# A change to a kernel

A Trainium2 kernel in raw Bass. Each change is traced through the code before it is run; then its result is given, and at the end why.

## The inputs

The reference program's inputs, by name, type and shape:

~~~text
x: float32 [8, 512, 256]
cond_1024: float32 [8, 256]
L0_cond_router_W: float32 [512, 8]
L0_cond_router_bias: float32 [8]
L0_cond_w1: float32 [256, 512]
L0_cond_w3: float32 [256, 512]
L0_cond_w2: float32 [512, 256]
L0_cond_W1e: float32 [8, 256, 256]
L0_cond_W2e: float32 [8, 256, 256]
L1_cond_Wxz: float32 [256, 256]
L1_cond_bxz: float32 [256]
L1_cond_Whz: float32 [256, 256]
L1_cond_bhz: float32 [256]
L1_cond_Wxr: float32 [256, 256]
L1_cond_bxr: float32 [256]
L1_cond_Whr: float32 [256, 256]
L1_cond_bhr: float32 [256]
L1_cond_Wxh: float32 [256, 256]
L1_cond_bxh: float32 [256]
L1_cond_Whh: float32 [256, 256]
L1_cond_bhh: float32 [256]
L1_cond_Whq: float32 [256, 256]
L1_cond_bhq: float32 [256]
~~~

## The kernel

This version passes the check below. Parts that the changes do not touch are left out, as marked.

~~~python
import concourse.bass as bass
from concourse import mybir
from contextlib import ExitStack
def moe_then_gru(nc, x, cond, router_w, router_b, w1, w3, w2, we1, we2,
                 wxz, bxz, whz, bhz, wxr, bxr, whr, bhr, wxh, bxh, whh, bhh, whq, bhq, out):
    F32 = mybir.dt.float32
    F32R = mybir.dt.float32r
    ALU = mybir.AluOpType
    ACT = mybir.ActivationFunctionType
    AX = mybir.AxisListType
    B, T, C = x.shape
    P = 128
    TS = P // B
    NT = T // TS
    KC = C // P
    HS = w1.shape[1]
    NE = we1.shape[0]
    HE = we1.shape[2]
    NSH = HS // P
    NUP = NSH + NE
    NDN = 1 + NE
    NG = 4
    GW = C // NG
    Q = 32
    NI = GW // Q
# ... lines 26 to 32 stand in the diff
    ctx = ExitStack()
    with ctx:
        def sb(name, shape, dtype=F32):
            return ctx.enter_context(nc.sbuf_tensor(name, shape, dtype))
        def sem(name):
            return ctx.enter_context(nc.semaphore(name))
        x_all = sb("x_all", [P, NT, C])
        xT_all = sb("xT_all", [P, NT, KC, P])
        cond_tok = sb("cond_tok", [P, C])
# ... lines 42 to 54 left out
        we2_sb = sb("we2_sb", [P, NE, HE // P, C])
# ... lines 56 to 59 left out
        bias_q = sb("bias_q", [P, C])
        ident = sb("ident", [P, P])
# ... lines 62 to 70 left out
        gates_all = sb("gates_all", [P, NT, NE])
        best = sb("best", [P, NT])
        den = sb("den", [P, NT])
# ... lines 74 to 85 stand in the diff
        w1_raw, w3_raw = (late_xT[:, KC * HS * (2 + i):KC * HS * (3 + i)].rearrange("p (k h) -> p k h", k=KC) for i in range(2))
        bias_h = late_xT[:, 0:NG * RW].rearrange("p (j c) -> p j c", j=NG)
        spent = gru_raw[:, :, :, :].rearrange("p r o c -> p (r o c)")
        xs = spent[:, 0:TS * RW].rearrange("p (t c) -> p t c", t=TS)
        spent = spent[:, TS * RW:]
        later_sig = spent[:, 0:NSH * PAIR].rearrange("p (u t) -> p u t", u=NSH)
        spent = spent[:, NSH * PAIR:]
        xproj = spent[:, 0:NG * RW].rearrange("p (j c) -> p j c", j=NG)
        y_out = spent[:, NG * RW + C:NG * RW + 2 * C]
# ... lines 95 to 109 left out
        up_ps = [ctx.enter_context(nc.psum_tensor(f"up_ps{i}", [P, 512], F32)) for i in range(2)]
        dn_ps = [ctx.enter_context(nc.psum_tensor(f"dn_ps{i}", [P, 512], F32)) for i in range(2)]
        misc = ctx.enter_context(nc.psum_tensor("misc", [P, 512], F32))
        aux = ctx.enter_context(nc.psum_tensor("aux", [P, 512], F32))
# ... lines 114 to 132 left out
        ld_late = [sem(f"ld_late{i}") for i in range(2)]
# ... lines 134 to 146 left out
        dn_done = sem("dn_done")
        acc_done = sem("acc_done")
        x1T_done = sem("x1T_done")
        x1T_ready = [sem(f"x1T_ready{i}") for i in range(2)]
        xp_done = sem("xp_done")
        xp_ready = sem("xp_ready")
# ... lines 153 to 180 left out
        x1_biased = sem("x1_biased")
        last_kept = sem("last_kept")
        y_ready = sem("y_ready")
        out_stored = sem("out_stored")
        EARLY = 4
        WEIGHTS = [(0, "x", 0), (2, "x", 1), (4, "x", 2), (1, "h", 0), (3, "h", 1), (5, "h", 2), (6, "q", 0)]
# ... lines 187 to 202 left out
        def evacuate(m):
# ... lines 204 to 209 left out
            _, part, gate = WEIGHTS[i]
            s = WSCALE[part][gate]
            if part == "x":
                return wxT[:, :, :, COLS[gate]], src[:, 0:KC * C].rearrange("p (k j n) -> p k j n", k=KC, j=NG), s
            if part == "h":
                return whT[:, gate, :, :].rearrange("p k c -> p (k c)"), src[:, 0:KC * C], s
            return wqT[:, :, :].rearrange("p k c -> p (k c)"), src[:, 0:KC * C], s
        def sig(p):
            return first_sig if p == 0 else later_sig
        UNITS = [~0, ~1, ~2, ~3] + list(range(NE))
# ... lines 220 to 291 stand in the diff
        def stages(n):
            return 0 <= n < NT, 0 <= n + 1 < NT, 0 <= n - 1 < NT
        def x1_bank(t):
            return misc if t % 2 == 0 else aux
        def last_bank(h):
            return misc if h else aux
# ... lines 298 to 302 left out
        def _(sp):
            def load_x(i, tiles):
                for n in range(tiles.start, tiles.stop):
                    sp.dma_start(x_all[:, n, :], x[:, n * TS:(n + 1) * TS, :]).then_inc(ld_x[i], 16)
            def load_gru(r):
                sp.dma_start(raw[r][:, :, :], gru_w[r].rearrange("(o p) c -> p o c", p=P)).then_inc(ld_gru, 16)
            load_x(0, slice(0, 2))
            sp.dma_start(w1_raw, w1.rearrange("(k p) h -> p k h", p=P)).then_inc(ld_w13[0], 16)
            sp.dma_start(w3_raw, w3.rearrange("(k p) h -> p k h", p=P)).then_inc(ld_w13[1], 16)
            sp.dma_start(we1_raw[:, 0:FEW], we1[0:FEW].rearrange("e (k p) h -> p e k h", p=P)).then_inc(ld_we1[0], 16)
            load_x(1, slice(2, EARLY))
            sp.dma_start(rw_sb[:, :, :], router_w.rearrange("(k p) e -> p k e", p=P)).then_inc(ld_router, 16)
            sp.dma_start(cond_tok[:, :], cond.rearrange("b (a c) -> b a c", a=1).to_broadcast([B, TS, C])).then_inc(ld_router, 16)
            sp.dma_start(rbias[:, :], router_b.rearrange("(a e) -> a e", a=1).to_broadcast([P, NE])).then_inc(ld_router, 16)
            sp.dma_start(w2_sb[:, :, :], w2.rearrange("(k p) c -> p k c", p=P)).then_inc(ld_w2, 16)
            sp.dma_start(we1_raw[:, FEW:], we1[FEW:].rearrange("e (k p) h -> p e k h", p=P)).then_inc(ld_we1[1], 16)
            for r, _, _ in WEIGHTS:
                load_gru(r)
            sp.dma_start(we2_sb[:, 0:FEW], we2[0:FEW].rearrange("e (k p) c -> p e k c", p=P)).then_inc(ld_we2[0], 16)
            sp.dma_start(we2_sb[:, FEW:], we2[FEW:].rearrange("e (k p) c -> p e k c", p=P)).then_inc(ld_we2[1], 16)
            sp.wait_ge(consts_ready, 1)
            for j in range(NG):
                sp.dma_start(h0_rows[Q * j:Q * j + B, :, :], cond[:, GW * j:GW * (j + 1)].rearrange("b (i q) -> b i q", i=NI)).then_inc(ld_h0, 16)
            for gate in range(GATES):
                for dst, src in ((bias_rows, gate_bx[gate]), (bias_h, gate_bh[gate])):
                    sp.dma_start(dst[:, :, COLS[gate]], src.rearrange("(a j n) -> a j n", a=1, j=NG)
                                 .to_broadcast([P, NG, GW])).then_inc(ld_bias, 16)
            sp.dma_start(bias_q[:, :], bhq.rearrange("(a c) -> a c", a=1).to_broadcast([P, C])).then_inc(ld_bias, 16)
            def load_late(t):
                for j in range(NG):
                    for b in range(2):
                        for k in range(KC):
# ... lines 335 to 341 stand in the diff
                groups = slice(q * NG // PIECES, (q + 1) * NG // PIECES)
                sp.wait_ge(xp_ready, PIECES * t + q + 1)
                sp.dma_start(by_group[groups, :, :].rearrange("j p c -> p j c"), xproj[:, groups, :]).then_inc(xp_stored[q], 16)
            def gate_rows(q, half, done):
                for j in range(q * NG // PIECES, (q + 1) * NG // PIECES):
                    src = by_group[j, :, :].rearrange("(b t) c -> b t c", b=B)[:, half * HALF:(half + 1) * HALF, :]
                    sp.dma_start(xs[Q * j:Q * j + B, half * HALF:(half + 1) * HALF, :], src).then_inc(done, 16)
            for q in range(PIECES):
                store_inputs(0, q)
            sp.wait_ge(xs_zeroed, 1)
            for q in range(PIECES):
                sp.wait_ge(xp_stored[q], 16)
# ... lines 354 to 356 left out
            sp.wait_ge(shared_ready, NSH)
            sp.wait_ge(we1_split, NE)
            def store_out(t):
                sp.wait_ge(y_ready, t + 1)
                sp.dma_start(out[:, t * TS:(t + 1) * TS, :], y_out[:, :]).then_inc(out_stored, 16)
            def store_last():
                for h in range(2):
                    cols = slice(h * P, (h + 1) * P)
# ... lines 365 to 391 left out
        def _(pool):
# ... lines 393 to 411 left out
        def _(act):
            def take(m):
                act.wait_ge(tr_done, m + 1)
                dst, src, s = evacuate(m)
                act.activation(dst, src, ACT.Copy, scale=s).then_inc(tr_act, 1)
# ... lines 417 to 423 left out
            def consume_up(p, place):
                u, ps = UNITS[place], up_ps[place % 2]
                act.wait_ge(up_done, len(UNITS) * p + place + 1)
# ... lines 427 to 437 stand in the diff
                    act.wait_ge(up_done, len(UNITS) * (p - 1))
                elif p == 0:
                    act.wait_ge(tr_act, 1)
                else:
                    act.wait_ge(tr_dve, 1)
                act.activation(x_high[:, p % 2, :, :, :].rearrange("p n k t -> p (n k t)"),
                               pair_xT(p), ACT.Copy).then_inc(x_high_ready, 1)
            def split_w13():
                for half in range(2):
                    cols = slice(half * HS // 2, (half + 1) * HS // 2)
                    for i, (raw_w, high) in enumerate(((w1_raw, w1_high), (w3_raw, w3_high))):
                        act.wait_ge(ld_w13[i], 16)
                        act.activation(high[:, :, cols], raw_w[:, :, cols], ACT.Copy).then_inc(w13_high_ready, 1)
            def split_we1(e):
                act.wait_ge(ld_we1[e >= FEW], 16)
                act.activation(we1_high[:, e, :, :], we1_raw[:, e, :, :], ACT.Copy).then_inc(we1_high_ready, 1)
            def seed_r(n, s):
# ... lines 455 to 458 left out
                act.activation(r_ps, xs[:, s, 0:GW], ACT.Copy).then_inc(seeded_r, 1)
            def seed_zc(n, s):
# ... lines 461 to 464 left out
                act.activation(zc_bank[:, 0:2 * GW], xs[:, s, GW:RW], ACT.Copy).then_inc(seeded_zc, 1)
            def keep_states(t):
# ... lines 467 to 469 left out
                act.activation(yst[:, :, :].rearrange("p i (b t) -> p i b t", b=B),
                               hist[:, :, :, :, 1].rearrange("p t i b -> p i b t"), ACT.Copy).then_inc(yst_ready, 1)
            def keep_all_but_last():
                act.wait_ge(hT_ready, NI * TS * NT)
                act.wait_ge(y_done, NT - 1)
                act.activation(yst_by_sequence[:, :, :, 0:TS - 1],
# ... lines 476 to 482 stand in the diff
            consume_up(0, 0)
            consume_up(0, 1)
            take(2)
            split_we1(0)
            consume_up(0, 2)
            split_we1(1)
            consume_up(0, 3)
            split_we1(2)
            score_tanh(0, slice(0, EARLY))
            for e in range(NE):
                if e + 3 < NE:
                    split_we1(e + 3)
                consume_up(0, NSH + e)
# ... lines 496 to 505 stand in the diff
            def body(n, scan, proj, outs):
                for s in range(TS):
                    p, r = place_of(n, s)
                    last = s + 1 == TS
                    after = (n, s + 1) if scan and not last else (n + 1, 0) if proj and last else None
                    if scan:
# ... lines 512 to 523 left out
                    if scan:
                        act.wait_ge(tz_ready, TS * n + s + 1)
                        act.activation(a_row[:, :, :], t_z[:, :, :], ACT.Copy, bias=0.5, scale=-0.5).then_inc(a_ready, 1)
# ... lines 527 to 537 left out
                    if after:
                        seed_zc(*after)
                    if 0 <= p < NPAIR and r in UP_ACT2:
# ... lines 541 to 548 stand in the diff
            chain = [0]
            def link(ins):
# ... lines 551 to 557 left out
            def take(m):
                dve.wait_ge(tr_done, m + 1)
                dst, src, s = evacuate(m)
                dve.tensor_scalar(dst, src, s, None, ALU.mult).then_inc(tr_dve, 1)
# ... lines 562 to 565 left out
            def add_base(i, tiles):
                dve.wait_ge(logits_done, i + 1)
                dve.tensor_tensor(logits[:, tiles, :], misc[:, 0:(tiles.stop - tiles.start) * NE].rearrange("p (n e) -> p n e", e=NE),
                                  over_tiles(rbase[:, :], tiles), ALU.add).then_inc(logits_ready, 1)
# ... lines 570 to 603 left out
            def shared_silu(p, u):
                dve.wait_ge(sig_done, NSH * p + u + 1)
                dve.scalar_tensor_tensor(sig(p)[:, u, :], sig(p)[:, u, :], 1.0, up_ps[u % 2][:, 0:PAIR], ALU.add, ALU.mult)\
                   .then_inc(silu_done, 1)
            def shared_hidden(p, u):
                dve.wait_ge(silu_done, NSH * p + u + 1)
                dve.tensor_tensor(hid[:, u, :], sig(p)[:, u, :], up_ps[u % 2][:, PAIR:2 * PAIR], ALU.mult).then_inc(shared_ready, 1)
# ... lines 611 to 618 left out
            def split_w13():
                for half in range(2):
                    cols = slice(half * HS // 2, (half + 1) * HS // 2)
                    for i, (low, raw_w, high) in enumerate(((w1_low, w1_raw, w1_high), (w3_low, w3_raw, w3_high))):
                        dve.wait_ge(w13_high_ready, 2 * half + i + 1)
                        dve.tensor_tensor(low[:, :, cols], raw_w[:, :, cols], high[:, :, cols].bitcast(F32), ALU.subtract).then_inc(w13_split, 1)
# ... lines 625 to 628 left out
            def accumulate(t, g):
                dve.wait_ge(dn_done, turn(t, g) + 1)
                if g > 0:
# ... lines 632 to 640 stand in the diff
                    dve.wait_ge(xp_stored[q], 16 * t)
                elif q == 0:
                    dve.wait_ge(bias_ready, GATES)
# ... lines 644 to 661 stand in the diff
                    dve.tensor_copy(yst_by_sequence[:, i, :, TS - 1], hist[:, TS - 1, i, :, 1]).then_inc(last_kept, 1)
                dve.wait_ge(x1_biased, NT)
                dve.wait_ge(out_stored, 16 * (NT - 1))
# ... lines 665 to 671 stand in the diff
            def late_xT(t):
                dve.wait_ge(ld_late[t % 2], 16 * LATE_LOADS * ((t - EARLY) // 2 + 1))
                dve.transpose(xT_all[:, place_xT(t), :, :].rearrange("p k t -> p (k t)"),
                              x_blocks[:, t % 2, :, :].rearrange("p k t -> p (k t)")).then_inc(late_xT_ready, 1)
            split_x(0)
            split_w13()
            shared(0, 0)
            take(1)
            shared(0, 1)
# ... lines 681 to 683 left out
            shared(0, 3)
            dve.wait_ge(logits_done, 1)
            link(dve.tensor_copy(rbase[:, :], misc[:, NT * NE:(NT + 1) * NE]))
            add_base(0, slice(0, EARLY))
            split_we1(2)
            ops = route(slice(0, EARLY))
            for op in ops[:len(ops) // 2]:
                op()
# ... lines 692 to 705 stand in the diff
                    dve.wait_ge(ld_h0, 16 * NG)
                    link(dve.transpose(h0T[:, :, :].rearrange("p i q -> p (i q)"), h0_rows[:, :, :].rearrange("p i q -> p (i q)")))
                    for i in range(NI):
                        dve.tensor_copy(hist[:, TS - 1, i, :, 1], h0T[:, i, 0:B]).then_inc(hT_ready, 1)
# ... lines 710 to 738 stand in the diff
                    g = NI * (TS * n + s)
                    p, r = place_of(n, s)
                    if scan:
# ... lines 742 to 744 left out
                        for i in range(NI):
                            dve.wait_ge(trT_done, g + i + 1)
                            dve.scalar_tensor_tensor(rhT[:, i, :], t_rT[:, i, 0:B], 1.0, old[:, i, :], ALU.add, ALU.mult)\
                               .then_inc(rhT_ready, 1)
                        dve.wait_ge(a_ready, TS * n + s + 1)
                        dve.transpose(factors[:, :, :, 1].rearrange("p i q -> p (i q)"), a_row[:, :, :].rearrange("p i q -> p (i q)"))\
# ... lines 751 to 756 stand in the diff
                    if scan:
                        dve.wait_ge(aT_done, TS * n + s + 1)
                        dve.scalar_tensor_tensor(terms[:, :, 0:B, 1], factors[:, :, 0:B, 1], 1.0, old, ALU.subtract, ALU.mult)
# ... lines 760 to 762 left out
                        for i in range(NI):
                            dve.wait_ge(thT_done, g + i + 1)
                            dve.tensor_tensor_scan(hist[:, s, i, :, :].rearrange("p b e -> p (b e)"),
# ... lines 766 to 780 stand in the diff
                        late_xT(2 * p + 2 + LATE_XT2[r])
                    if 0 < p + 1 < NPAIR and r == X_LOW2:
                        split_x(p + 1)
            iterations(body)
            finish_last()
        @block.tensor
        def _(pe):
            pe.wait_ge(ident_ready, 1)
            pe.wait_ge(consts_ready, 1)
            def warm(count):
                for _ in range(count):
                    pe.matmul(aux[:, 0:P], zeros[:, :], zeros[:, :], start=True, stop=True).then_inc(warmed, 1)
            def transposes(m):
# ... lines 794 to 802 left out
                else:
                    r, part, _ = WEIGHTS[i]
# ... lines 805 to 827 left out
            def product(ps, col, cols, lhsT, rhs, first, last):
                for j in reversed(range(NG)):
                    done = pe.matmul(ps[Q * j:Q * (j + 1), col:col + cols], lhsT[:, Q * j:Q * (j + 1)], rhs,
                                     start=first, stop=last, tile_position=(0, Q * j), skip_group_check=True)
                return done
            def up(p, m):
                place, half, k, product3 = m // UP_MM, m % UP_MM // (3 * KC), m % (3 * KC) // 3, m % 3
                u = UNITS[place]
                if p == 0 and place < NSH and m % (3 * KC) == 0:
                    pe.wait_ge(w13_split, 2 * (place // 2) + half + 1)
                if m % UP_MM == 0:
                    if place == 0:
                        pe.wait_ge(x_split, p + 1)
                    if p == 0 and u >= 0:
                        pe.wait_ge(we1_split, u + 1)
                    if place < 2:
                        if p > 0:
                            pe.wait_ge(gelu_ready, NE * p - 1 + place)
                    elif place < 2 + NSH:
                        pe.wait_ge(shared_ready, NSH * p + place - 1)
                    else:
                        pe.wait_ge(gelu_ready, NE * p + place - NSH - 1)
                low_w, low_x = product3 == 2, product3 == 1
                if u < 0:
                    w = ((w1_low if low_w else w1_high) if half == 0 else (w3_low if low_w else w3_high))[:, k, ~u * P:(~u + 1) * P]
                else:
                    w = (we1_low if low_w else we1_high)[:, u, k, half * P:(half + 1) * P]
                done = pe.matmul(up_ps[place % 2][:, half * PAIR:(half + 1) * PAIR], w, (x_low if low_x else x_high)[:, p % 2, :, k, :],
                                 start=(m % UP_MM == 0), stop=(m % (3 * KC) == 3 * KC - 1), skip_group_check=True)
                if m % UP_MM == UP_MM - 1:
                    done.then_inc(up_done, 1)
            def full_product(ps, cols, lhsT, rhs, first, last):
                return pe.matmul(ps[:, 0:cols], lhsT, rhs, start=first, stop=last, skip_group_check=True)
# ... lines 861 to 872 stand in the diff
                        pe.wait_ge(ld_we2[g > FEW], 16)
                    if g > 0 and t % 2 == 0:
                        pe.wait_ge(gelu_ready, NE * (t // 2) + g)
                if g == 0:
                    if t % 2 == 0 and begin == 0:
# ... lines 878 to 888 stand in the diff
            def transpose_x1(t):
                pe.wait_ge(acc_done, turn(t, NGR - 1) + 1)
                if t < 2:
                    pe.wait_ge(logits_ready, 1)
                if t >= EARLY - 2 and t % 2 == 0 and t + 2 < NT:
                    pe.wait_ge(logits_ready, t // 2 + 1)
# ... lines 895 to 906 stand in the diff
                if full:
                    done = full_product(dn_ps[q], PCOLS, x1T[:, t % 2, k, :], rhs, k == 0, k == KC - 1)
                else:
                    done = product(dn_ps[q], 0, PCOLS, x1T[:, t % 2, k, :], rhs, k == 0, k == KC - 1)
                if k == KC - 1:
                    done.then_inc(xp_done, 1)
            def tile_logits(t, k):
                if k == 0:
                    pe.wait_ge(late_xT_ready, t - EARLY + 1)
                done = product(misc, t % 2 * NE, NE, xT_all[:, place_xT(t), k, :], rw_sb[:, k, :], k == 0, k == KC - 1)
                if t % 2 == 1 and k == KC - 1:
                    done.then_inc(logits_done, 1)
            def output(t, i):
                if i == 0:
# ... lines 921 to 927 stand in the diff
                    done.then_inc(y_done, 1)
            def last_output():
                pe.wait_ge(y_ready, NT - 1)
                pe.wait_ge(yst_ready, NT)
                for h in range(2):
                    for i in range(NI):
                        pe.wait_ge(last_kept, i + 1)
                        done = product(last_bank(h), 0, P, yst[:, i, :], wqT[:, i, h * P:(h + 1) * P], i == 0, i == NI - 1)
                    done.then_inc(y_done, 1)
            def fill_up(p, r, scan):
# ... lines 938 to 963 stand in the diff
            def gate_product(ps, gate, lhsT, k):
                for j in reversed(range(NG)):
                    done = pe.matmul(ps[Q * j:Q * j + B, :], lhsT[:, k, :], whT[:, gate, k, j * GW:(j + 1) * GW], start=False,
                                     stop=(k == NI - 1), tile_position=(0, Q * j), skip_group_check=True)
                return done
            def keep_busy():
                pe.wait_ge(gelu_ready, NE * NPAIR - 1)
                product(up_ps[0], 0, PAIR, zeros, w2_sb[:, 0, 0:PAIR], True, True).then_inc(kept_busy, 1)
            def unit(p, place):
                for m in range(UP_MM * place, UP_MM * (place + 1)):
                    up(p, m)
            def whole_down(t, g):
                for k in range(chunks_of(g)):
                    down(t, g, k, full=True)
# ... lines 978 to 980 left out
            for place in range(NSH):
                unit(0, place)
                if place == 1:
                    transposes(1)
                    transposes(2)
            early_logits()
# ... lines 987 to 1002 stand in the diff
            for m in range(UP_MM // 2, UP_MM):
                up(1, m)
            for q in range(PIECES):
                for k in range(KC):
# ... lines 1007 to 1021 stand in the diff
                    g = NI * (TS * n + s)
                    p, r = place_of(n, s)
                    if scan:
                        if (n, s) == (0, 0):
                            pe.wait_ge(seeded_r, 1)
                        for k in range(NI):
                            pe.wait_ge(hT_ready, g + k + 1)
                            done = gate_product(r_ps, 0, hT, k)
                        done.then_inc(r_done, 1)
                        pe.wait_ge(seeded_zc, TS * n + s + 1)
                        for k in range(NI):
                            done = gate_product(z_ps, 1, hT, k)
                        done.then_inc(z_done, 1)
                    fill_up(p, r, scan)
                    if scan:
                        for k in range(NI):
# ... lines 1038 to 1040 left out
                            done = gate_product(c_ps, 2, rhT, k)
# ... lines 1042 to 1049 left out
def kernel(**inputs):
# ... lines 1051 to 1055 left out
    for name in _INS:
        a = np.ascontiguousarray(inputs[name])
        arrays[f"in_{name}"] = a
        args.append(nc.dram_tensor(f"in_{name}", a.shape, mybir.dt.from_np(a.dtype), kind="ExternalInput").ap())
    args.append(nc.dram_tensor("out_0", arrays["in_x"].shape, mybir.dt.float32, kind="ExternalOutput").ap())
# ... lines 1061 to 1063 left out
~~~

## The check

Each version is built for the chip and then run in the instruction-level simulator with its race detector on. The run must end, and the outputs must be finite and agree with the reference within bounds. A version can fail by a data race, a semaphore race, a deadlock, NaN or inf, wrong values, a read of memory that it has not written, or a refusal by the build. The simulator fills memory that was never written with NaN and refuses most reads of bytes that still belong to an earlier tile.

## Change 1, to the kernel above

~~~diff
--- before.py
+++ after.py
@@ -26,7 +26,7 @@
     GATES = 3
     RW = GATES * GW
     PAIR = 2 * P
-    HRING = 3
+    XRING = NT // 2
     TOP_K = 2
     SHARE = 1.0 / (1 + TOP_K)
     HALF = TS // 2
@@ -74,12 +74,12 @@
         rden = sb("rden", [P, NT])
         okay = sb("okay", [P, NT])
         hid = sb("hid", [P, NSH, PAIR])
-        hid_e = sb("hid_e", [P, HRING, HE // P, PAIR])
         x_high = sb("x_high", [P, 2, 2, KC, P], F32R)
         x_low = sb("x_low", [P, 2, 2, KC, P], F32R)
         x1T = sb("x1T", [P, 2, KC, P])
         late_x = x_all[:, NT // 2:, :].rearrange("p n c -> p (n c)")
         we1_raw = late_x.rearrange("p (e k h) -> p e k h", e=NE, k=KC)
+        hid_e = late_x.rearrange("p (e k t) -> p e k t", e=NE, k=HE // P)
         first_sig = x_all[:, NT // 2 - 4:NT // 2, :].rearrange("p n c -> p (n c)").rearrange("p (u t) -> p u t", u=NSH)
         late_xT = xT_all[:, NT // 2:, :, :].rearrange("p n k t -> p (n k t)")
         x_blocks = xT_all[:, 8:10, :, :]
@@ -220,72 +220,72 @@
         NGR = 1 + NE
         UP_MM = 2 * KC * 3
         SPAN = 2 * TS
-        FIRST_STEP = 6
+        FIRST_STEP = 7
         FIRST_R = SPAN - FIRST_STEP - TS
         NPAIR = NT // 2
         PIECES = 2
         PCOLS = GATES * C // PIECES
-        PROJ1 = {2: (-2, 0, 0), 3: (-2, 0, 1), 4: (-2, 1, 0), 5: (-2, 1, 1), 8: (-1, 0, 0), 9: (-1, 0, 1), 10: (-1, 1, 0), 11: (-1, 1, 1)}
-        X1_2 = {1: -2, 7: -1}
-        OUT2 = {2: -4, 22: -3}
-        DOWN1 = range(12, SPAN)
-        DOWN2 = (15, 28, 31)
-        LAST_DOWN2 = {0: -2, 6: -1}
-        UP1 = [3 if r in (0, 1, 6, 7) else 0 for r in range(SPAN)]
-        UP2 = [0 if r in OUT2 or r in DOWN2 or r in LAST_DOWN2 else 3 if r in X1_2 else 6 if r in (8, 10, 13, 14, 16, 18, 19, 20, 23, 24, 25) else 5
-               for r in range(SPAN)]
-        GAP1, UP_GAP2, begin = [], [], 0
-        for r in range(SPAN):
-            middle = begin + UP1[r]
-            end = middle + UP2[r]
-            GAP1.append(range(begin, middle))
-            UP_GAP2.append(range(middle, end))
+        PROJ1 = {2: (-2, 0, 0), 3: (-2, 0, 1), 4: (-2, 1, 0), 5: (-2, 1, 1), 18: (-1, 0, 0), 19: (-1, 0, 1), 20: (-1, 1, 0), 21: (-1, 1, 1)}
+        X1_2 = {1: -2, 17: -1}
+        OUT2 = {2: -4, 18: -3}
+        LAST_DOWN2 = {0: -2, 16: -1}
+        UP_ORDER = [SPAN - 1] + [r for r in range(SPAN - 1) if r not in OUT2 and r not in LAST_DOWN2]
+        SIX_UPS = (4, 12, 14, 20, 22, 24, 26, 28)
+        UP_GAP2, begin = {}, 0
+        for r in UP_ORDER:
+            end = begin + (3 if r in X1_2 else 6 if r in SIX_UPS else 5)
+            UP_GAP2[r] = range(begin, end)
             begin = end
         assert begin == len(UNITS) * UP_MM
         def chunks_of(g):
             return NSH if g == 0 else HE // P
         def in_slots(kind, i, tile, count):
             return [(kind, i, tile, part, 0, 2) for part in range(count)]
-        HALVES = [(g, tile, k, h) for g in range(NGR - 1) for tile in range(2) for k in range(chunks_of(g)) for h in range(2)]
+        FIRST_HALVES = [(0, k, h) for k in range(chunks_of(0)) for h in range(2)]
+        NEXT_HALVES = [(g, k, h) for g in range(1, NGR - 1) for k in range(chunks_of(g)) for h in range(2)]
         DOWNS1 = {r: [] for r in range(SPAN)}
         GAP2 = {r: [] for r in range(SPAN)}
-        at = 0
-        for r in DOWN1:
-            for slots, size in ((DOWNS1, 3), (GAP2, 4 if r in DOWN2 else 0)):
-                halves = HALVES[at:at + size]
-                at += size
-                for g, tile, k in dict.fromkeys(half[:3] for half in halves):
-                    taken = [half[3] for half in halves if half[:3] == (g, tile, k)]
-                    slots[r].append(("down", g, tile, k, taken[0], taken[-1] + 1))
-        assert at == len(HALVES)
+        def place_downs(r, tile, halves):
+            for g, k in dict.fromkeys(half[:2] for half in halves):
+                taken = [half[2] for half in halves if half[:2] == (g, k)]
+                DOWNS1[r].append(("down", g, tile, k, taken[0], taken[-1] + 1))
+        for base, here in ((22, 0), (6, -1)):
+            for i in range(10):
+                place_downs(base + i, here, NEXT_HALVES[3 * i:3 * i + 3])
+        for early, here, later in ((15, 0, 0), (SPAN - 1, -1, 1)):
+            place_downs(early, later, FIRST_HALVES[0:2])
+            for i in range(2):
+                place_downs((early + 1 + i) % SPAN, here, FIRST_HALVES[3 * i + 2:3 * i + 5])
         for r, tile in OUT2.items():
             GAP2[r] = in_slots("out", 0, tile, NI)
         for r, tile in LAST_DOWN2.items():
             GAP2[r] = in_slots("down", NE, tile, HE // P)
-        ADD2 = {0: [(NE, -2)], 6: [(NE, -1)], 14: [(0, 0)], 15: [(0, 1)], 17: [(1, 0)], 18: [(1, 1)], 19: [(2, 0)], 21: [(2, 1)], 23: [(3, 0)],
-                24: [(3, 1)], 25: [(4, 0)], 26: [(4, 1)], 27: [(5, 0)], 28: [(5, 1)], 29: [(6, 0)], 30: [(6, 1)], 31: [(7, 0), (7, 1)]}
-        UP_ACT2 = {3: 0, 6: 1, 8: 2, 10: 3, 13: 4, 15: 5, 18: 6, 20: 7, 23: 8, 25: 9, 27: 10, 31: 11}
-        X1_EVEN2, X1_ODD2 = 1, 7
-        SILU1 = {4: 0, 7: 1, 9: 2, 12: 3}
-        HIDDEN2 = {4: 0, 7: 1, 9: 2, 12: 3}
-        HEAD_UNITS = [u for r, u in SILU1.items() if r < FIRST_R]
-        BIAS2 = {3: (0, -2), 5: (1, -2), 10: (0, -1), 11: (1, -1)}
-        FINISH2 = {2: -4, 22: -3}
-        BIASED1 = {3: -3, 23: -2}
-        X_HIGH2, X_LOW2 = 14, 16
-        LATE_XT2 = {8: 0, 13: 1}
-        LOGITS2 = {11: (0, 0), 12: (0, 1), 15: (1, 0), 17: (1, 1)}
-        BASE1, TANH1 = 18, 19
-        ROUTE_AHEAD1 = [r for r in range(20, SPAN) if r != 23]
-        ROUTE1 = [0, 1, 2, 5, 6, 8, 10, 11, 13, 14, 15, 16, 17]
+        ADD2 = {0: [(8, -2)], 1: [(0, -1)], 7: [(1, -1)], 8: [(2, -1)], 9: [(3, -1)], 11: [(4, -1)], 12: [(5, -1)], 13: [(6, -1)], 15: [(7, -1)],
+                16: [(8, -1)], 17: [(0, 0)], 23: [(1, 0)], 24: [(2, 0)], 25: [(3, 0)], 27: [(4, 0)], 28: [(5, 0)], 29: [(6, 0)], 31: [(7, 0)]}
+        UP_ACT2 = {3: 0, 6: 1, 8: 2, 10: 3, 13: 4, 15: 5, 20: 6, 22: 7, 24: 8, 26: 9, 28: 10, 31: 11}
+        SILU1 = {4: 0, 7: 1, 9: 2, 11: 3}
+        HIDDEN1 = {5: 0, 8: 1, 10: 2, 12: 3}
+        BIAS2 = {3: (0, -2), 5: (1, -2), 19: (0, -1), 21: (1, -1)}
+        FINISH2 = {2: -4, 18: -3}
+        BIASED1 = {3: -3, 19: -2}
+        LATE_XT2 = {14: 0, 20: 1}
+        X_HIGH2, X_LOW2 = 21, 22
+        LOGITS2 = {15: (0, 0), 19: (0, 1), 21: (1, 0), 23: (1, 1)}
+        BASE1, TANH1 = 24, 25
+        ROUTE_AHEAD1 = [r for r in range(26, SPAN) for _ in range(2)]
+        ROUTE1 = [0, 1, 2, 6, 13, 14, 15, 16, 17, 18, 20, 21]
         LATE_LOADS = NG * 2 * KC + 1
         def place_xT(t):
             return t if t < EARLY else EARLY + t % 4
         def pair_xT(p):
             at = place_xT(2 * p)
             return xT_all[:, at:at + 2, :, :].rearrange("p n k t -> p (n k t)")
+        def x_of(t):
+            return x_all[:, t % XRING, :]
         def turn(t, g):
-            return 2 * (NGR * (t // 2) + g) + t % 2
+            return NGR * t + g
+        def down_bank(g):
+            return dn_ps[0] if g % 2 == 1 or g == NE else dn_ps[1]
         def place_of(n, s):
             sp = s + TS * ((n + 1) % 2)
             return (n + 1) // 2 + (sp >= FIRST_STEP), (sp - FIRST_STEP) % SPAN
@@ -335,7 +335,7 @@
                             src = x[b::2, t * TS:(t + 1) * TS, k * P + Q * j:k * P + Q * (j + 1)].rearrange("i t c -> t i c")
                             sp.dma_start(x_blocks[Q * j + TS * b:Q * j + TS * (b + 1), t % 2, k, :]
                                          .rearrange("t (i c) -> t i c", i=NG), src).then_inc(ld_late[t % 2], 16)
-                sp.dma_start(x_all[:, t, :], x[:, t * TS:(t + 1) * TS, :]).then_inc(ld_late[t % 2], 16)
+                sp.dma_start(x_of(t), x[:, t * TS:(t + 1) * TS, :]).then_inc(ld_late[t % 2], 16)
             load_late(EARLY)
             load_late(EARLY + 1)
             def store_inputs(t, q):
@@ -427,11 +427,9 @@
                 if u < 0:
                     act.activation(sig(p)[:, ~u, :], ps[:, 0:PAIR], ACT.Tanh, scale=0.5).then_inc(sig_done, 1)
                 else:
-                    if u >= HRING:
-                        act.wait_ge(dn_done, turn(2 * p + 1, u - HRING + 1) + 1)
-                    elif p > 0:
-                        act.wait_ge(dn_done, turn(2 * p - 1, (u - NE) % HRING + NE - HRING + 1) + 1)
-                    act.activation(hid_e[:, u % HRING, :, :].rearrange("p k t -> p (k t)"), ps[:, 0:2 * PAIR], ACT.Gelu)\
+                    if p > 0:
+                        act.wait_ge(dn_done, turn(2 * p - 1, u + 1) + 1)
+                    act.activation(hid_e[:, u, :, :].rearrange("p k t -> p (k t)"), ps[:, 0:2 * PAIR], ACT.Gelu)\
                        .then_inc(gelu_ready, 1)
             def split_x(p):
                 if p > 1:
@@ -476,7 +474,7 @@
                                hist[:, 0:TS - 1, :, :, 1].rearrange("p t i b -> p i b t"), ACT.Copy).then_inc(yst_ready, 1)
             def copy_x1T(t):
                 act.wait_ge(x1T_done, t + 1)
-                act.activation(x1T[:, t % 2, :, :].rearrange("p k t -> p (k t)"), x1_bank(t)[:, 0:C], ACT.Copy).then_inc(x1T_ready[1], 1)
+                act.activation(x1T[:, t % 2, :, :].rearrange("p k t -> p (k t)"), x1_bank(t)[:, 0:C], ACT.Copy).then_inc(x1T_ready[t % 2], 1)
             take(0)
             split_x(0)
             split_w13()
@@ -496,10 +494,10 @@
                 take_round(e)
                 if e == NE - 2:
                     split_x(1)
-            for u in HEAD_UNITS:
-                if u == 2:
-                    copy_x1T(1)
-                consume_up(1, u)
+            copy_x1T(0)
+            for r, u in UP_ACT2.items():
+                if r < FIRST_R:
+                    consume_up(1, u)
             act.wait_ge(xs_first, 16 * NG)
             seed_r(0, 0)
             seed_zc(0, 0)
@@ -541,8 +539,8 @@
                         consume_up(p, UP_ACT2[r])
                     if 0 < p + 1 < NPAIR and r == X_HIGH2:
                         split_x(p + 1)
-                    if 0 < p <= NPAIR and r == X1_ODD2:
-                        copy_x1T(2 * p - 1)
+                    if 0 < p <= NPAIR and r in X1_2:
+                        copy_x1T(2 * p + X1_2[r])
             iterations(body)
         @block.vector
         def _(dve):
@@ -632,9 +630,8 @@
                     dve.wait_ge(acc_done, turn(t, g - 1) + 1)
                 if g == 1 and t % 2 == 0:
                     dve.wait_ge(gates_ready, max(t // 2, 1))
-                dve.scalar_tensor_tensor(x_all[:, t, :], dn_ps[t % 2][:, 0:C],
-                                         0.5 * SHARE if g == 0 else gates_all[:, t, g - 1:g],
-                                         x_all[:, t, :], ALU.mult, ALU.add).then_inc(acc_done, 1)
+                dve.scalar_tensor_tensor(x_of(t), down_bank(g)[:, 0:C], 0.5 * SHARE if g == 0 else gates_all[:, t, g - 1:g],
+                                         x_of(t), ALU.mult, ALU.add).then_inc(acc_done, 1)
             def add_bias(t, q):
                 dve.wait_ge(xp_done, PIECES * t + q + 1)
                 if t > 0:
@@ -644,18 +641,15 @@
                 cols = slice(q * PCOLS, (q + 1) * PCOLS)
                 dve.tensor_tensor(xproj[:, :, :].rearrange("p j c -> p (j c)")[:, cols], dn_ps[q][:, 0:PCOLS],
                                   bias_rows[:, :, :].rearrange("p j c -> p (j c)")[:, cols], ALU.add).then_inc(xp_ready, 1)
-            def copy_x1T(t):
-                dve.wait_ge(x1T_done, t + 1)
-                dve.tensor_copy(x1T[:, t % 2, :, :].rearrange("p k t -> p (k t)"), x1_bank(t)[:, 0:C]).then_inc(x1T_ready[0], 1)
             def add_output_bias(t):
                 dve.wait_ge(x1T_done, t + 1)
-                dve.tensor_tensor(x_all[:, t, :], x_all[:, t, :], bias_q[:, :], ALU.add).then_inc(x1_biased, 1)
+                dve.tensor_tensor(x_of(t), x_of(t), bias_q[:, :], ALU.add).then_inc(x1_biased, 1)
             def finish_out(t):
                 dve.wait_ge(y_done, t + 1)
                 dve.wait_ge(x1_biased, t + 1)
                 if t > 0:
                     dve.wait_ge(out_stored, 16 * t)
-                dve.tensor_tensor(y_out[:, :], aux[:, 0:C], x_all[:, t, :], ALU.add).then_inc(y_ready, 1)
+                dve.tensor_tensor(y_out[:, :], aux[:, 0:C], x_of(t), ALU.add).then_inc(y_ready, 1)
             def finish_last():
                 for i in range(NI):
                     dve.wait_ge(hT_ready, NI * TS * NT + i + 1)
@@ -665,7 +659,7 @@
                 for h in range(2):
                     cols = slice(h * P, (h + 1) * P)
                     dve.wait_ge(y_done, NT + h)
-                    dve.tensor_tensor(y_out[:, cols], last_bank(h)[:, 0:P], x_all[:, NT - 1, cols], ALU.add).then_inc(y_ready, 1)
+                    dve.tensor_tensor(y_out[:, cols], last_bank(h)[:, 0:P], x_of(NT - 1)[:, cols], ALU.add).then_inc(y_ready, 1)
             def shared(p, u):
                 shared_silu(p, u)
                 shared_hidden(p, u)
@@ -692,14 +686,12 @@
             accumulate(0, 0)
             for op in ops[len(ops) // 2:]:
                 op()
-            accumulate(1, 0)
             split_we1(3)
             for e in range(2, NE):
                 if e + 2 < NE:
                     split_we1(e + 2)
                 take_round(e)
                 accumulate(0, e - 1)
-                accumulate(1, e - 1)
                 if e == 4:
                     gate_biases()
                 if e == 5:
@@ -710,29 +702,32 @@
                 if e == NE - 2:
                     split_x(1)
             accumulate(0, NE - 1)
-            accumulate(1, NE - 1)
             accumulate(0, NE)
-            copy_x1T(0)
-            shared(1, 0)
+            accumulate(1, 0)
+            shared_silu(1, 0)
             for q in range(PIECES):
                 add_bias(0, q)
-            accumulate(1, NE)
-            for u in HEAD_UNITS[1:]:
-                shared(1, u)
-            late_xT(EARLY)
+            shared_hidden(1, 0)
+            shared_silu(1, 1)
+            shared_hidden(1, 1)
+            for g in range(1, NGR):
+                if [r for r in range(FIRST_R) if (g, -1) in ADD2.get(r, ())]:
+                    accumulate(1, g)
             def late_routing(p, r):
                 if r == BASE1 and EARLY <= 2 * p + 2 < NT:
                     add_base(p, slice(2 * p + 2, 2 * p + 4))
                 if r in ROUTE_AHEAD1:
-                    first_tile, at = 2 * p + 2, ROUTE_AHEAD1.index(r)
+                    first_tile, places, before = 2 * p + 2, ROUTE_AHEAD1, 0
                 elif r in ROUTE1:
-                    first_tile, at = 2 * p, len(ROUTE_AHEAD1) + ROUTE1.index(r)
+                    first_tile, places, before = 2 * p, ROUTE1, len(ROUTE_AHEAD1)
                 else:
                     return
                 if EARLY <= first_tile < NT:
                     ops = route(slice(first_tile, first_tile + 2))
                     assert len(ops) == len(ROUTE_AHEAD1) + len(ROUTE1)
-                    ops[at]()
+                    for at, place in enumerate(places):
+                        if place == r:
+                            ops[before + at]()
             def body(n, scan, proj, outs):
                 for s in range(TS):
                     old = hist[:, (s - 1) % TS, :, :, 1]
@@ -751,6 +746,8 @@
                            .then_inc(aT_done, 1)
                     if 0 <= p < NPAIR and r in SILU1:
                         shared_silu(p, SILU1[r])
+                    if 0 <= p < NPAIR and r in HIDDEN1:
+                        shared_hidden(p, HIDDEN1[r])
                     if r in BIASED1 and 0 <= 2 * p + BIASED1[r] < NT:
                         add_output_bias(2 * p + BIASED1[r])
                     late_routing(p, r)
@@ -766,15 +763,11 @@
                                                    factors[:, i, 0:B, :].rearrange("p b e -> p (b e)"),
                                                    terms[:, i, 0:B, :].rearrange("p b e -> p (b e)"),
                                                    0.0, ALU.mult, ALU.subtract).then_inc(hT_ready, 1)
-                    if 0 <= p < NPAIR and r in HIDDEN2:
-                        shared_hidden(p, HIDDEN2[r])
                     for group, tile in ADD2.get(r, ()):
                         if 0 <= 2 * p + tile < NT:
                             accumulate(2 * p + tile, group)
                     if r in BIAS2 and 0 <= 2 * p + BIAS2[r][1] < NT:
                         add_bias(2 * p + BIAS2[r][1], BIAS2[r][0])
-                    if 0 < p <= NPAIR and r == X1_EVEN2:
-                        copy_x1T(2 * p - 2)
                     if r in FINISH2 and 0 <= 2 * p + FINISH2[r] < NT - 1:
                         finish_out(2 * p + FINISH2[r])
                     if r in LATE_XT2 and EARLY < 2 * p + 2 + LATE_XT2[r] < NT:
@@ -861,12 +854,14 @@
             def down(t, g, k, begin=0, end=2, full=False):
                 cols = slice((t % 2) * P, (t % 2 + 1) * P)
                 if k == 0 and begin == 0:
-                    if g == 0 and t > 1:
-                        pe.wait_ge(xp_ready, PIECES * (t - 1) + 1 - t % 2)
-                    if g == NE and t % 2 == 1:
-                        pe.wait_ge(xp_ready, PIECES * t)
-                    if g > 0 or t > 1:
-                        pe.wait_ge(acc_done, turn(t, g - 1) + 1)
+                    if g == 0 and t > 0:
+                        pe.wait_ge(acc_done, turn(t - 1, NE - 2) + 1)
+                    if g in (1, 2) and t > 0:
+                        pe.wait_ge(xp_ready, PIECES * (t - 1) + g)
+                    elif g == NE:
+                        pe.wait_ge(acc_done, turn(t, NE - 1) + 1)
+                    elif g >= 2:
+                        pe.wait_ge(acc_done, turn(t, g - 2) + 1)
                     if t == 0 and g == 0:
                         pe.wait_ge(ld_w2, 16)
                     if t == 0 and g in (1, FEW + 1):
@@ -878,11 +873,11 @@
                         pe.wait_ge(shared_ready, NSH * (t // 2) + k + 1)
                     lhsT, w = hid[:, k, cols], w2_sb[:, k, :]
                 else:
-                    lhsT, w = hid_e[:, (g - 1) % HRING, k, cols], we2_sb[:, g - 1, k, :]
+                    lhsT, w = hid_e[:, g - 1, k, cols], we2_sb[:, g - 1, k, :]
                 if full:
-                    done = full_product(dn_ps[t % 2], C, lhsT, w, k == 0, k == chunks_of(g) - 1)
+                    done = full_product(down_bank(g)[:, begin * P:], (end - begin) * P, lhsT, w[:, begin * P:end * P], k == 0 and begin == 0, k == chunks_of(g) - 1)
                 else:
-                    done = product(dn_ps[t % 2], begin * P, (end - begin) * P, lhsT, w[:, begin * P:end * P],
+                    done = product(down_bank(g), begin * P, (end - begin) * P, lhsT, w[:, begin * P:end * P],
                                    k == 0 and begin == 0, k == chunks_of(g) - 1)
                 if k == chunks_of(g) - 1 and end == 2:
                     done.then_inc(dn_done, 1)
@@ -895,12 +890,12 @@
                 if t % 2 == 1 and t > 1:
                     pe.wait_ge(y_ready, t - 2)
                 for k in range(KC):
-                    done = pe.transpose(x1_bank(t)[:, k * P:(k + 1) * P], x_all[:, t, k * P:(k + 1) * P], ident[:, :])
+                    done = pe.transpose(x1_bank(t)[:, k * P:(k + 1) * P], x_of(t)[:, k * P:(k + 1) * P], ident[:, :])
                 done.then_inc(x1T_done, 1)
             def project(t, q, k, full=False):
                 if k == 0:
-                    if t % 2 == 1:
-                        pe.wait_ge(xp_ready, PIECES * (t - 1) + q + 1)
+                    if q == 1 and t + 1 < NT:
+                        pe.wait_ge(acc_done, turn(t + 1, 0) + 1)
                     if q == 0:
                         pe.wait_ge(x1T_ready[t % 2], t // 2 + 1)
                 rhs = wxT[:, k, :, :].rearrange("p j c -> p (j c)")[:, q * PCOLS:(q + 1) * PCOLS]
@@ -921,7 +916,9 @@
                     pe.wait_ge(yst_ready, t + 1)
                     if t % 2 == 1 and t + 2 < NT:
                         pe.wait_ge(x1T_ready[1], (t + 3) // 2)
-                    elif t > 0:
+                    elif t == 0:
+                        pe.wait_ge(x1T_ready[1], 1)
+                    else:
                         pe.wait_ge(y_ready, t)
                 done = product(aux, 0, C, yst[:, i, :], wqT[:, i, :], i == 0, i == NI - 1)
                 if i == NI - 1:
@@ -938,26 +935,26 @@
                 if r in PROJ1 and 0 <= 2 * p + PROJ1[r][0] < NT:
                     tile, q, k = PROJ1[r]
                     project(2 * p + tile, q, k)
-                elif 0 <= p < NPAIR:
-                    for m in GAP1[r]:
-                        up(p, m)
-                    for _, g, tile, k, begin, end in DOWNS1[r]:
-                        down(2 * p + tile, g, k, begin, end)
-                elif scan and p >= NPAIR:
-                    keep_busy()
+                else:
+                    downs = [(2 * p + tile, g, k, begin, end) for _, g, tile, k, begin, end in DOWNS1[r] if 0 <= 2 * p + tile < NT]
+                    for piece in downs:
+                        down(*piece)
+                    if scan and not downs:
+                        keep_busy()
             def fill_rest(p, r, scan):
                 if r in X1_2 and 0 <= 2 * p + X1_2[r] < NT:
                     transpose_x1(2 * p + X1_2[r])
-                if 0 <= p < NPAIR:
-                    for m in UP_GAP2[r]:
-                        up(p, m)
+                pair = p + 1 if r == UP_ORDER[0] else p
+                ups = UP_GAP2[r] if r in UP_GAP2 and 0 <= pair < NPAIR else ()
+                for m in ups:
+                    up(pair, m)
                 for kind, g, tile, part, begin, end in GAP2[r]:
                     t = 2 * p + tile
                     if kind == "down" and 0 <= t < NT:
                         down(t, g, part, begin, end)
                     elif kind == "out" and 0 <= t < NT - 1:
                         output(t, part)
-                if scan and p >= NPAIR and r not in LAST_DOWN2 and r not in OUT2:
+                if scan and r in UP_GAP2 and not ups:
                     keep_busy()
                 if r in LOGITS2 and EARLY <= 2 * p + 2 + LOGITS2[r][0] < NT:
                     tile_logits(2 * p + 2 + LOGITS2[r][0], LOGITS2[r][1])
@@ -987,16 +984,17 @@
             m = len(HEAD_TR)
             for e in range(NE):
                 unit(0, NSH + e)
-                downs = [(e, 0)] if e < 2 else [(0, e - 1), (1, e - 1)]
+                downs = [(0, e)]
                 for at in range(max(len(ROUND_TR[e]), len(downs))):
                     if at < len(ROUND_TR[e]):
                         transposes(m)
                         m += 1
                     if at < len(downs):
                         whole_down(*downs[at])
-            whole_down(0, NE - 1)
-            whole_down(1, NE - 1)
+            for k in range(NSH - 1):
+                down(1, 0, k, full=True)
             whole_down(0, NE)
+            down(1, 0, NSH - 1, full=True)
             for m in range(UP_MM // 2):
                 up(1, m)
             transpose_x1(0)
@@ -1007,15 +1005,12 @@
                     project(0, q, k, full=True)
             for m in range(UP_MM, 2 * UP_MM):
                 up(1, m)
-            whole_down(1, NE)
             set_bits()
-            for m in range(2 * UP_MM, GAP1[FIRST_R].start):
+            for r in range(6, FIRST_R):
+                for _, g, tile, k, begin, end in DOWNS1[r]:
+                    down(2 + tile, g, k, begin, end, full=True)
+            for m in range(2 * UP_MM, UP_GAP2[FIRST_R].start):
                 up(1, m)
-                if m == 2 * UP_MM + 5:
-                    transpose_x1(1)
-            for r in range(FIRST_R):
-                if r in PROJ1 and PROJ1[r][0] == -1:
-                    project(1, *PROJ1[r][1:], full=True)
             def body(n, scan, proj, outs):
                 for s in range(TS):
                     hT = hist[:, (s - 1) % TS, :, :, 1]
~~~

### Trace

**Step 1. Hunks in order.**
- Constants: `HRING` goes and `XRING = NT // 2` comes.
- Buffers: `hid_e` becomes a view of `late_x`, the bytes of `we1_raw`.
- Schedule: `FIRST_STEP` 7, new `PROJ1`, `X1_2`, `OUT2`, `UP_GAP2`, `DOWNS1`, `ADD2`, `UP_ACT2`, `SILU1`, `HIDDEN1`, `LATE_XT2`, `LOGITS2`; `x_of`, new `turn`, `down_bank`.
- SP: late x loads go to `x_of(t)`.
- ACT: gelu waits and slot; `copy_x1T` for both parities, `x1T_ready[t % 2]`; head order.
- DVE: `accumulate` reads `down_bank(g)`; `copy_x1T` removed; head accumulates one tile at a time; **`late_xT(EARLY)` removed**; routing and `shared_hidden` moved.
- PE: `down`, `project` and `output` waits; `fill_up`, `fill_rest`; head downs.

**Step 2. Sizes.** `TS * b` for two b inside a 32-partition group gives TS=16, B=8. `PROJ1` and the column slices use C=256, KC=2, NI=2. `ADD2` reaches group 8, so NE=8; NSH=4 and HE//P=2. The view `e=8, k=2, t=PAIR=256` needs 4096 elements, so NT=32 and XRING=16. `hid_e[:, u]` covers exactly `we1_raw[:, u]`.

**Step 3. May gelu overwrite raw weights that are still being read?** For p=0, `up` does `pe.wait_ge(we1_split, u + 1)` before unit u, and gelu waits `up_done` for that unit. The DVE split itself came after the ACT split (`we1_high_ready`). Slot u is dead when gelu writes it. For p>0, `dn_done, turn(2 * p - 1, u + 1) + 1` covers the odd tile, the last reader.

**Step 4. Is the x ring reused too early?** Tile t lands on tile t-16. `FINISH2` handles 2p-4 at r=2 and 2p-3 at r=18, about five periods before its slot is reloaded. The SP loop that issues those loads is left out. `store_out` waits `y_ready` on SP. Nothing printed contradicts the reuse.

**Step 5. Up schedule.** Sizes: r=31 takes 5, r=1 takes 3, r=3 takes 5, r=4 takes 6; running ends are 5, 8, 13, 19, 24 (r5), 29, 34, 39 (r8), 44, 49 (r10), 54, 60 (r12), 65, 71, 76 (r15), 79 (r17), 84 (r19), 90, 95, 101, 106, 112 (r24), 117, 123, 128, 134 (r28), 139, 144. The assert holds. Unit 3 starts at m=36 in r=8 and needs `shared_ready` for unit 1, which `HIDDEN1` gives at r=8 before the scan. Unit 4 starts in r=10, with unit 2 hidden at r=10. Both DVE instructions precede anything that needs PE's `fill_rest`, so no cycle arises.

**Step 6. Down banks.** Groups 0, 2, 4, 6 use `dn_ps[1]`; 1, 3, 5, 7, 8 use `dn_ps[0]`. g=0 waits for (t-1, 6); `project` q=1 waits for (t, 0); g=1 and g=2 wait `xp_ready` of t-1; g=8 waits for g=7. The 28 next halves finish g1 to g7 at r=7, 8, 9, 11, 12, 13, 15 (and 16 later), which is `ADD2`. `dn_done` order: (t,8) at r=0, (t+1,0) at r=1, matching `turn`. Whether the head transposes use these banks is in left-out lines.

**Step 7. Does `hid` get overwritten early?** `shared_hidden` waits only `silu_done`. In the head `accumulate(1, 0)` on DVE waits for down(1,0) first; in steady state `ADD2[1]` = (0,-1) precedes `HIDDEN1` at r=5. Closed by those waits.

**Step 8. Could `keep_busy` stall PE?** It waits `gelu_ready` 127. `PROJ1` (2-5, 18-21) and `DOWNS1` (0, 1, 6-17, 22-31) cover all 32 r, so `not downs` is not true at p=1. Fine early.

**Step 9. First places.** `place_of(0, 0)`: sp=16, p=1, r=9. FIRST_R = 32-7-16 = 9. The head runs `UP_ACT2` units 0, 1, 2 and downs r=6..8 of tile 1; PE ups stop at 39. DVE accumulates (1,1) and (1,2) in the head; PE's down(1,3) waits acc(1,1), which is available.

**Step 10. Who transposes tile 4 now?** The head call `late_xT(EARLY)` is gone. The body guard is unchanged context: `if r in LATE_XT2 and EARLY < 2 * p + 2 + LATE_XT2[r] < NT:`. The new slots are r=14 (offset 0) and r=20 (offset 1). At p=1, r=14: 2+2+0 = 4, and `4 < 4` is false. At p=1, r=20: 5, so `late_xT(5)` runs. Tile 4 is never transposed, and `late_xT_ready` is still 0 after r=14.

**Step 11. Who waits for it?** `LOGITS2[15] = (0, 0)`, guarded by `EARLY <= 2 * p + 2 + ...`: 4 <= 4 is true at p=1. `tile_logits(4, 0)` does `pe.wait_ge(late_xT_ready, t - EARLY + 1)`, a wait for 1. The only next increment is DVE's `late_xT(5)` at r=20.

**Step 12. Can DVE reach r=20 with PE held at r=15?** Tile 0 is scanned in r=9..24, so r=15 is step s=6. DVE step s=7 waits `trT_done` for that step. That comes from the reset gate, whose product `gate_product(r_ps, 0, hT, k)` PE issues for s=7 only after `fill_rest` of s=6. PE's sequencer runs its stream in order, so the product is never issued. DVE stops at r=16, and `late_xT(5)` is never issued. PE and DVE wait for each other, on every schedule.

**Step 13. Anything met before?** In r=9..15: down(1,7) waits acc(1,5), made at r=12; down(2,0) waits acc(1,6), made at r=13; `shared_ready` for pair 1 is complete at r=12. `split_x(2)` is at r=21, beyond the stop. `copy_x1T(0)` feeds `x1T_ready[0]`, which `project(0, ...)` awaits. No conflict shows up before the stall.

**Step 14. Weighing.** The certain fault is the missing transpose of tile 4: PE waits at p=1, r=15 for an increment that DVE can only make after PE continues. Were it not to hang, tile 4's x split and logits would read memory that was never written, but that comes later. Unseen bank use in the head and the SP order remain smaller risks. The forecast is a deadlock.

Verdict before the run: it deadlocks (chance of passing: 3 in 100).

### Result

The version deadlocked.

~~~text
DeadlockException: Deadlock detected!
simulate(): machine quiescent with 53 timeline(s) still parked — deadlock:
  core 0 I-138: parked on SemWait { wait: SyncWait { sync_type: semaphore, id: 141, ant_name: Some("xp_ready"), wait_mode: sem_ge_imm, wait_value: Some(3), wait_reg: None }, receive_overhead_ns: 0 }
  core 0 I-1402: parked on SemWait { wait: SyncWait { sync_type: semaphore, id: 157, ant_name: Some("r_done"), wait_mode: sem_ge_imm, wait_value: Some(8), wait_reg: None }, receive_overhead_ns: 8 }
  core 0 I-22581: parked on SemWait { wait: SyncWait { sync_type: semaphore, id: 122, ant_name: Some("late_xT_ready"), wait_mode: sem_ge_imm, wait_value: Some(1), wait_reg: None }, receive_overhead_ns: 29 }
[cut]
~~~

## Trying a fix

Steps 10 to 12 found it: `late_xT_ready` at 1 is the wait of `tile_logits(4, 0)`, and `r_done` at 8 is the unissued reset product of s=7. The strict guard skips tile 4; admitting EARLY puts its transpose at r=14, the slot that the new schedule gives it.

~~~diff
--- before.py
+++ after.py
@@ -771,5 +771,5 @@
                     if r in FINISH2 and 0 <= 2 * p + FINISH2[r] < NT - 1:
                         finish_out(2 * p + FINISH2[r])
-                    if r in LATE_XT2 and EARLY < 2 * p + 2 + LATE_XT2[r] < NT:
+                    if r in LATE_XT2 and EARLY <= 2 * p + 2 + LATE_XT2[r] < NT:
                         late_xT(2 * p + 2 + LATE_XT2[r])
                     if 0 < p + 1 < NPAIR and r == X_LOW2:
~~~

DVE now issues `late_xT(4)` at p=1, r=14, before PE's wait at r=15, and `late_xT(5)` at r=20 before the logits and split of r=21. Its load is issued by SP near the start. No buffer grows. The remaining risk is a second fault in later periods, where the rings, the banks and the left-out SP loop were not reached; the printed down and accumulate orders agree there, so a pass is likely. Chance of passing: 78 in 100.

The patched version passed the check.

The patched version passed the check but was not run on a chip. The patch cures the fault: the missing transpose of tile 4 is restored in the slot of the new `LATE_XT2`, with no added wait but the `ld_late` one of `late_xT` itself, and nothing of the change is given up. The run ends, so the forecast's second fault did not show in the later periods. The printed lines show no other place with this slip.

## Why change 1 failed

The rule that decides the case is in the code: every tile that the consumer's guard admits has to be produced, in the loop or by a head call, and the engine that makes the increment has to be able to reach it without anything that comes after the wait. Before the change the head call `late_xT(EARLY)` served the one tile that the strict guard in the body left out.

A chip would hang too, since the wait cannot be satisfied; the debugging page of the Trainium skill lists unsatisfiable semaphore waits as a cause of hangs.

The trace in hindsight. The forecast of a deadlock was right, and steps 10 to 12 decided it.

In step 6, "`project` q=1 waits for (t, 0)" is one tile short for `project`'s own t: in the code `project(t, 1, k)` at `k == 0` waits for `turn(t + 1, 0) + 1`, the accumulate of the next tile's group 0, which uses the same bank `dn_ps[1]`. The deadlock does not turn on it.

Step 4 leans on left-out lines: "about five periods before its slot is reloaded" needs the SP loop that issues the late loads, and the step did not test `first_sig` in tiles 12 to 15. Step 6 left the banks of the head transposes open. The deadlock settles neither. The patched version differs from the failing one only in the guard, and it passed with both as they stand.

To carry over. When a change moves a per-tile producer from a head call into a scheduled loop, evaluate the producer's guard and the consumer's guard at the first and the last tile, count any head call that remains, and check that the producing engine can reach the increment without anything that the consumer issues after its wait.
